# Router logits in the attention block: hi/lo weights packed into one stationary tile, summed by a fold matmul in place of the transpose

A Trainium2 kernel in raw Bass, reviewed for correctness before it was run.

## The reference

~~~python
import numpy as np
import jax
import jax.numpy as jnp
def _softmax(x, axis=-1):
    return jax.nn.softmax(x, axis=axis)
def _gelu(x):
    return jax.nn.gelu(x, approximate=True)
def _silu(x):
    return jax.nn.silu(x)
def _sigmoid(x):
    return jax.nn.sigmoid(x)
def _layernorm(x, axis=-1, eps=1e-05):
    m = jnp.mean(x, axis=axis, keepdims=True)
    v = jnp.var(x, axis=axis, keepdims=True)
    return (x - m) / jnp.sqrt(v + eps)
def _scatter_add(tgt, idx, src, axis=0):
    return tgt.at[idx].add(src)
def _segment_sum(src, seg, n):
    return jax.ops.segment_sum(src, seg, n)
kernel_name = 'mk_seq_postln_d1_jaxref_r4_80aa3b'
def setup_inputs(seed: int=0):
    np.random.seed(seed)
    _w = jnp.asarray
    def _L0_attn_setup():
        import jax, jax.numpy as jnp
        import numpy as np
        GROUP = 64
        MAX_REL = 32
        def _silu(x):
            return x * jax.nn.sigmoid(x)
        def _ln(x, w, b, eps=1e-05):
            m = x.mean(-1, keepdims=True)
            v = ((x - m) ** 2).mean(-1, keepdims=True)
            return (x - m) / jnp.sqrt(v + eps) * w + b
        def _rope(x):
            n, d = (x.shape[-2], x.shape[-1])
            half = d // 2
            pos = jnp.arange(n, dtype=x.dtype)
            inv_freq = 10000.0 ** (-jnp.arange(half, dtype=x.dtype) / half)
            sinusoid = pos[:, None] * inv_freq[None, :]
            sin, cos = (jnp.sin(sinusoid), jnp.cos(sinusoid))
            x1, x2 = (x[..., :half], x[..., half:])
            return jnp.concatenate([x1 * cos - x2 * sin, x2 * cos + x1 * sin], axis=-1)
        key = jax.random.key(seed)
        ks = jax.random.split(key, 8)
        B, N, D, QK, H = (4, 1024, 256, 64, 512)
        s = 0.02
        return {'x': jax.random.normal(ks[0], (B, N, D), dtype=jnp.float32), 'ln1_w': jnp.ones((D,), jnp.float32), 'ln1_b': jnp.zeros((D,), jnp.float32), 'Wqk': jax.random.normal(ks[1], (QK, D), jnp.float32) * s, 'bqk': jnp.zeros((QK,), jnp.float32), 'Wv': jax.random.normal(ks[2], (H, D), jnp.float32) * s, 'bv': jnp.zeros((H,), jnp.float32), 'Wg': jax.random.normal(ks[3], (H, D), jnp.float32) * s, 'bg': jnp.zeros((H,), jnp.float32), 'Wo': jax.random.normal(ks[4], (D, H), jnp.float32) * s, 'bo': jnp.zeros((D,), jnp.float32), 'ln2_w': jnp.ones((D,), jnp.float32), 'ln2_b': jnp.zeros((D,), jnp.float32), 'gamma': jax.random.normal(ks[5], (4, QK), jnp.float32) * 0.02, 'beta': jnp.zeros((4, QK), jnp.float32), 'pos_emb': jax.random.normal(ks[6], (2 * MAX_REL + 1,), jnp.float32)}
    _L0_attn_in = _L0_attn_setup()
    def _L0_ffn_setup():
        import jax, jax.numpy as jnp
        import numpy as np
        import math
        N_EMBD = 256
        HIDDEN = 4 * N_EMBD
        N_EXPERTS = 8
        TOP_K = 2
        B, T = (4, 512)
        def new_gelu(x):
            c = math.sqrt(2.0 / math.pi)
            return 0.5 * x * (1.0 + jnp.tanh(c * (x + 0.044715 * x * x * x)))
        def _moe_forward(x, Wfc_s, bfc_s, Wproj_s, bproj_s, Wr, Wfc, bfc, Wproj, bproj):
            Bb, Tt, C = x.shape
            xf = x.reshape(Bb * Tt, C)
            N = Bb * Tt
            shared = new_gelu(xf @ Wfc_s + bfc_s) @ Wproj_s + bproj_s
            logits = xf @ Wr
            probs = jax.nn.softmax(logits, axis=-1)
            topk_p, topk_i = jax.lax.top_k(probs, TOP_K)
            topk_p = topk_p / jnp.sum(topk_p, axis=-1, keepdims=True)
            gate = jnp.zeros((N, N_EXPERTS), dtype=xf.dtype)
            gate = gate.at[jnp.arange(N)[:, None], topk_i].add(topk_p)
            routed = jnp.zeros_like(xf)
            for e in range(N_EXPERTS):
                h = new_gelu(xf @ Wfc[e] + bfc[e]) @ Wproj[e] + bproj[e]
                routed = routed + h * gate[:, e:e + 1]
            return (shared + routed).reshape(Bb, Tt, C)
        key = jax.random.key(seed)
        ks = jax.random.split(key, 10)
        s = 0.02
        return {'x': jax.random.normal(ks[0], (B, T, N_EMBD), dtype=jnp.float32), 'Wfc_s': jax.random.normal(ks[1], (N_EMBD, HIDDEN), dtype=jnp.float32) * s, 'bfc_s': jnp.zeros((HIDDEN,), dtype=jnp.float32), 'Wproj_s': jax.random.normal(ks[2], (HIDDEN, N_EMBD), dtype=jnp.float32) * s, 'bproj_s': jnp.zeros((N_EMBD,), dtype=jnp.float32), 'Wr': jax.random.normal(ks[3], (N_EMBD, N_EXPERTS), dtype=jnp.float32) * s, 'Wfc': jax.random.normal(ks[4], (N_EXPERTS, N_EMBD, HIDDEN), dtype=jnp.float32) * s, 'bfc': jnp.zeros((N_EXPERTS, HIDDEN), dtype=jnp.float32), 'Wproj': jax.random.normal(ks[5], (N_EXPERTS, HIDDEN, N_EMBD), dtype=jnp.float32) * s, 'bproj': jnp.zeros((N_EXPERTS, N_EMBD), dtype=jnp.float32)}
    _L0_ffn_in = _L0_ffn_setup()
    _d = {'L0_attn_x': _L0_attn_in['x'], 'L0_attn_ln1_w': _L0_attn_in['ln1_w'], 'L0_attn_ln1_b': _L0_attn_in['ln1_b'], 'L0_attn_Wqk': _L0_attn_in['Wqk'], 'L0_attn_bqk': _L0_attn_in['bqk'], 'L0_attn_Wv': _L0_attn_in['Wv'], 'L0_attn_bv': _L0_attn_in['bv'], 'L0_attn_Wg': _L0_attn_in['Wg'], 'L0_attn_bg': _L0_attn_in['bg'], 'L0_attn_Wo': _L0_attn_in['Wo'], 'L0_attn_bo': _L0_attn_in['bo'], 'L0_attn_ln2_w': _L0_attn_in['ln2_w'], 'L0_attn_ln2_b': _L0_attn_in['ln2_b'], 'L0_attn_gamma': _L0_attn_in['gamma'], 'L0_attn_beta': _L0_attn_in['beta'], 'L0_attn_pos_emb': _L0_attn_in['pos_emb'], 'L0_ffn_Wfc_s': _L0_ffn_in['Wfc_s'], 'L0_ffn_bfc_s': _L0_ffn_in['bfc_s'], 'L0_ffn_Wproj_s': _L0_ffn_in['Wproj_s'], 'L0_ffn_bproj_s': _L0_ffn_in['bproj_s'], 'L0_ffn_Wr': _L0_ffn_in['Wr'], 'L0_ffn_Wfc': _L0_ffn_in['Wfc'], 'L0_ffn_bfc': _L0_ffn_in['bfc'], 'L0_ffn_Wproj': _L0_ffn_in['Wproj'], 'L0_ffn_bproj': _L0_ffn_in['bproj']}
    _x0 = _d['L0_attn_x']
    _d['L0_attn_x'] = jax.random.normal(jax.random.fold_in(jax.random.key(seed), 1), (8, 512, 256), dtype=_x0.dtype)
    del _x0
    return _d
def reference(L0_attn_x, L0_attn_ln1_w, L0_attn_ln1_b, L0_attn_Wqk, L0_attn_bqk, L0_attn_Wv, L0_attn_bv, L0_attn_Wg, L0_attn_bg, L0_attn_Wo, L0_attn_bo, L0_attn_ln2_w, L0_attn_ln2_b, L0_attn_gamma, L0_attn_beta, L0_attn_pos_emb, L0_ffn_Wfc_s, L0_ffn_bfc_s, L0_ffn_Wproj_s, L0_ffn_bproj_s, L0_ffn_Wr, L0_ffn_Wfc, L0_ffn_bfc, L0_ffn_Wproj, L0_ffn_bproj):
    def _L0_attn_ref(x, ln1_w, ln1_b, Wqk, bqk, Wv, bv, Wg, bg, Wo, bo, ln2_w, ln2_b, gamma, beta, pos_emb):
        import jax, jax.numpy as jnp
        import numpy as np
        GROUP = 64
        MAX_REL = 32
        def _silu(x):
            return x * jax.nn.sigmoid(x)
        def _ln(x, w, b, eps=1e-05):
            m = x.mean(-1, keepdims=True)
            v = ((x - m) ** 2).mean(-1, keepdims=True)
            return (x - m) / jnp.sqrt(v + eps) * w + b
        def _rope(x):
            n, d = (x.shape[-2], x.shape[-1])
            half = d // 2
            pos = jnp.arange(n, dtype=x.dtype)
            inv_freq = 10000.0 ** (-jnp.arange(half, dtype=x.dtype) / half)
            sinusoid = pos[:, None] * inv_freq[None, :]
            sin, cos = (jnp.sin(sinusoid), jnp.cos(sinusoid))
            x1, x2 = (x[..., :half], x[..., half:])
            return jnp.concatenate([x1 * cos - x2 * sin, x2 * cos + x1 * sin], axis=-1)
        b, n, d = x.shape
        G = GROUP
        x = _ln(x, ln1_w, ln1_b)
        qk = _silu(x @ Wqk.T + bqk)
        v = _silu(x @ Wv.T + bv)
        heads = qk[..., None, :] * gamma + beta
        quad_q, lin_q, quad_k, lin_k = (heads[..., i, :] for i in range(4))
        quad_q, lin_q, quad_k, lin_k = map(_rope, (quad_q, lin_q, quad_k, lin_k))
        g = n // G
        rs = lambda t: t.reshape(b, g, G, t.shape[-1])
        qq, lq, qkk, lk, vg = map(rs, (quad_q, lin_q, quad_k, lin_k, v))
        idx = jnp.arange(G)
        dist = jnp.clip(jnp.abs(idx[:, None] - idx[None, :]), 0, MAX_REL)
        bias = pos_emb[dist]
        quad_att = jnp.einsum('bgid,bgjd->bgij', qq, qkk) / G + bias
        attn = jax.nn.relu(quad_att) ** 2
        quad_out = jnp.einsum('bgij,bgje->bgie', attn, vg)
        lin_kv = jnp.einsum('bgnd,bgne->bde', lk, vg) / n
        lin_out = jnp.einsum('bgnd,bde->bgne', lq, lin_kv)
        qo = quad_out.reshape(b, n, -1)
        lo = lin_out.reshape(b, n, -1)
        gate = _silu(x @ Wg.T + bg)
        out = gate * (qo + lo)
        out = out @ Wo.T + bo
        return _ln(out, ln2_w, ln2_b)
    def _L0_ffn_ref(x, Wfc_s, bfc_s, Wproj_s, bproj_s, Wr, Wfc, bfc, Wproj, bproj):
        import jax, jax.numpy as jnp
        import numpy as np
        import math
        N_EMBD = 256
        HIDDEN = 4 * N_EMBD
        N_EXPERTS = 8
        TOP_K = 2
        B, T = (4, 512)
        def new_gelu(x):
            c = math.sqrt(2.0 / math.pi)
            return 0.5 * x * (1.0 + jnp.tanh(c * (x + 0.044715 * x * x * x)))
        def _moe_forward(x, Wfc_s, bfc_s, Wproj_s, bproj_s, Wr, Wfc, bfc, Wproj, bproj):
            Bb, Tt, C = x.shape
            xf = x.reshape(Bb * Tt, C)
            N = Bb * Tt
            shared = new_gelu(xf @ Wfc_s + bfc_s) @ Wproj_s + bproj_s
            logits = xf @ Wr
            probs = jax.nn.softmax(logits, axis=-1)
            topk_p, topk_i = jax.lax.top_k(probs, TOP_K)
            topk_p = topk_p / jnp.sum(topk_p, axis=-1, keepdims=True)
            gate = jnp.zeros((N, N_EXPERTS), dtype=xf.dtype)
            gate = gate.at[jnp.arange(N)[:, None], topk_i].add(topk_p)
            routed = jnp.zeros_like(xf)
            for e in range(N_EXPERTS):
                h = new_gelu(xf @ Wfc[e] + bfc[e]) @ Wproj[e] + bproj[e]
                routed = routed + h * gate[:, e:e + 1]
            return (shared + routed).reshape(Bb, Tt, C)
        return _moe_forward(x, Wfc_s, bfc_s, Wproj_s, bproj_s, Wr, Wfc, bfc, Wproj, bproj)
    x = L0_attn_x
    x = _layernorm(x + _L0_attn_ref(x, L0_attn_ln1_w, L0_attn_ln1_b, L0_attn_Wqk, L0_attn_bqk, L0_attn_Wv, L0_attn_bv, L0_attn_Wg, L0_attn_bg, L0_attn_Wo, L0_attn_bo, L0_attn_ln2_w, L0_attn_ln2_b, L0_attn_gamma, L0_attn_beta, L0_attn_pos_emb), axis=-1)
    x = _layernorm(x + _L0_ffn_ref(x, L0_ffn_Wfc_s, L0_ffn_bfc_s, L0_ffn_Wproj_s, L0_ffn_bproj_s, L0_ffn_Wr, L0_ffn_Wfc, L0_ffn_bfc, L0_ffn_Wproj, L0_ffn_bproj), axis=-1)
    return x
_drawn_inputs = setup_inputs
def setup_inputs(seed=0):
    import zlib
    import numpy as np
    out = dict(_drawn_inputs(seed))
    spreads = {'L0_attn_ln1_w': (1.0, 0.2),
     'L0_attn_ln1_b': (0.0, 0.1),
     'L0_attn_bqk': (0.0, 2.0),
     'L0_attn_bv': (0.0, 0.1),
     'L0_attn_bg': (0.0, 0.1),
     'L0_attn_bo': (0.0, 0.1),
     'L0_attn_ln2_w': (1.0, 0.2),
     'L0_attn_ln2_b': (0.0, 0.1),
     'L0_attn_beta': (0.0, 0.8),
     'L0_ffn_bfc_s': (0.0, 0.1),
     'L0_ffn_bproj_s': (0.0, 0.1),
     'L0_ffn_bfc': (0.0, 0.323),
     'L0_ffn_bproj': (0.0, 0.1)}
    factors = {'L0_attn_Wqk': 8.0, 'L0_attn_gamma': 8.0}
    for name, (base, spread) in spreads.items():
        noise = np.random.default_rng([zlib.crc32(name.encode()), seed]).standard_normal(out[name].shape)
        drawn = base * np.exp(spread * noise) if base else spread * noise
        out[name] = jnp.asarray(drawn.astype(out[name].dtype))
    for name, factor in factors.items():
        out[name] = (out[name] * factor).astype(out[name].dtype)
    return out
~~~

## The kernel before

This version passed the check below.

Parts that the change does not touch are left out, as marked.

~~~python
from contextlib import ExitStack
import numpy as np
import concourse.bass as bass
from concourse import mybir
F32 = mybir.dt.float32
F32R = mybir.dt.float32r
BF16 = mybir.dt.bfloat16
I32 = mybir.dt.int32
U32 = mybir.dt.uint32
ALU = mybir.AluOpType
ACT = mybir.ActivationFunctionType
AX = mybir.AxisListType.X
P = 128
B, T, D = 8, 512, 256
N = B * T
QK = 64
E = 512
G = 64
MAX_REL = 32
HID = 1024
NE = 8
KD = D // P
KE = E // P
KH = HID // P
TT = T // P
NT = N // P
S = 512
ST = S // P
HS = S // 2
HT = HS // P
SHARED = N // S
FIRST = SHARED - 4
UNITS = (2 * N - NE) // HS + NE
BIG = (UNITS - NE) // 2
SMALL = UNITS - 2 * BIG
assert SMALL >= NE
ROUTED = BIG + SMALL
assert ROUTED % 2 == 0
SLOTS = UNITS * HS
COLS = SLOTS // P
ROW = D + 2
EPS = 1e-5
LO = 32
BR = LO + 1
RSQRT_SEED = float(0x5F3759DF)
BQK, GQ, GK, BQ, BK, L1W, L1B, BG = 0, 2, 4, 6, 8, 10, 12, 14
NVEC = 18
# ... lines 48 to 85 left out
def moments(nc, link, st, mean, var, tmp):
    part = lambda i: st[:, :, i]
    nc.vector.tensor_tensor(mean, part(1), part(4), ALU.add)
    nc.vector.tensor_tensor(tmp, part(1), part(4), ALU.subtract)
    link(nc.vector.tensor_tensor(var, part(2), part(5), ALU.add))
    nc.vector.tensor_scalar(mean, mean, 0.5, None, ALU.mult)
# ... lines 92 to 94 left out
def build(nc, a, out):
    ctx = ExitStack()
    def sem(name):
        return ctx.enter_context(nc.semaphore(name))
    XHL = nc.dram_tensor("x1_parts", (B, P, 2 * KD * T), F32, kind="Internal").ap()
    X1D = nc.dram_tensor("x1_rows", (N, ROW), F32, kind="Internal").ap()
    RES = nc.dram_tensor("residual_sums", (N + S, D), F32, kind="Internal").ap()
    with ctx:
        keep = lambda n, s, t: ctx.enter_context(nc.sbuf_tensor("k_" + n, s, t))
        ident = keep("ident", [P, P], F32)
        ones2 = keep("ones2", [P, P], F32R)
        logits = keep("logits", [P, NT, NE], F32)
        wstage = keep("wstage", [P, 2, KD * HID], F32)
        SHW = 1 - FIRST % 2
# ... lines 109 to 117 left out
        bank = [ctx.enter_context(nc.psum_tensor(f"bank{i}", [P, 512], F32)) for i in range(8)]
        attention(nc, a, locals())
        experts(nc, a, out, locals())
def attention(nc, a, shared):
    ident, ones2, logits = (shared[k] for k in ("ident", "ones2", "logits"))
    wstage, wfc1, wpj1, bpj_raw, bpj = (shared[k] for k in ("wstage", "wfc1", "wpj1", "bpj_raw", "bpj"))
    xTh, xTl, uh, ld_xT = (shared[k] for k in ("xTh", "xTl", "uh", "ld_xT"))
    fc_mm, h_ev, hh_rd, hl_rd, pj_mm, bank = (shared[k] for k in ("fc_mm", "h_ev", "hh_rd", "hl_rd", "pj_mm", "bank"))
    bfc, SHW = shared["bfc"], shared["SHW"]
    XHL, X1D, RES = (shared[k] for k in ("XHL", "X1D", "RES"))
    with ExitStack() as ctx:
        sb = lambda n, s, t=F32: ctx.enter_context(nc.sbuf_tensor("s_" + n, s, t))
        sem = lambda n: ctx.enter_context(nc.semaphore(n))
        pair = lambda n, s: [sb(n + p, s, F32R) for p in "hl"]
        vec = sb("vec", [P, NVEC])
        rope = sb("rope", [P, 2, T])
        offs = sb("offs", [P, 2, T])
        bias = sb("bias", [P, G])
        ln2 = sb("ln2", [P, 2, D])
        wr = sb("wr", [P, KD, NE])
        wqk, wv, wg, wo = (pair(n, s) for n, s in (("wqk", [P, KD, P]), ("wv", [P, KD, E]),
                                                   ("wg", [P, KD, E]), ("wo", [P, KE, D])))
        wrh, wrl = pair("wr", [P, KD, NE])
        bv2 = sb("bv2", [P, E], F32R)
        bo2 = sb("bo2", [P, D], F32R)
        ones_raw = sb("ones_raw", [P, P])
        x_in = sb("x_in", [P, TT, D])
        x_res = sb("x_res", [P, TT, D])
        xn = sb("xn", [P, TT, D])
        xT = sb("xT", [P, KD, T])
        v = sb("v", [P, TT, E])
        qk = sb("qk", [P, 2, T])
        qkr = sb("qkr", [P, 2, T])
        heads = sb("heads", [P, 2, T])
        kT = sb("kT", [P, TT, P])
        att = sb("att", [P, TT, P])
        kvh, kvl = pair("kv", [P, E])
        lq = sb("lq", [P, T], F32R)
        u = sb("u", [P, KE, T])
        ul = sb("ul", [P, KE, T], F32R)
        z = sb("z", [P, TT, D])
        lgT = sb("lgT", [P, T])
        x1 = sb("x1", [P, TT, D])
        x1T = sb("x1T", [P, KD, T])
        x1h, x1l = pair("x1", [P, KD, T])
        st = sb("st", [P, 2 * TT, 6])
        mean = sb("mean", [P, 2 * TT])
# ... lines 165 to 173 left out
        raw_bv, raw_bo = raw[0:BR, 3584:3584 + E], shared["bpj_raw"][1 - SHW]
        ld_v0, ld_c0, ld_c1, ld_c = sem("norm_consts_loaded"), sem("bias_rows_loaded"), sem("rope_loaded"), sem("consts_loaded")
        ld_w = [sem(f"{n}_loaded") for n in ("wqk", "wv", "wg", "wo")]
        ld_x, ld_r = sem("x_loaded"), sem("residual_loaded")
        ld_s = sem("shared_weights_loaded")
        filled = sem("spare_rows_filled")
        wh_rd, wl_rd, split_s = sem("weights_hi_ready"), sem("weights_lo_ready"), sem("shared_weights_split")
        dve_own, scale_rd = sem("vector_own"), sem("scales_ready")
        xn_ready, xT_mm, xT_ev, xTh_rd, xTl_rd = (sem(n) for n in ("xn_ready", "xT_transposed", "xT_evacuated", "xTh_ready", "xTl_ready"))
        v_mm, v_ev, q_mm, q_ev, qkr_rd, heads_rd = (sem(n) for n in ("v_product", "v_ready", "qk_product", "qk_ready", "qk_roped", "heads_ready"))
        o_mm, o_ev, g_mm, g_ev = (sem(n) for n in ("o_product", "o_evacuated", "gate_product", "gate_ready"))
        lqh_rd, lql_rd, lq_rd, kvl_rd = (sem(n) for n in ("lin_q_hi_ready", "lin_q_lo_ready", "lin_q_lo_moved", "kv_lo_ready"))
        kT_mm, kT_ev, sc_mm, att_rd, kv_mm, kv_ev = (sem(n) for n in ("kT_transposed", "kT_ready", "scores_product", "att_ready", "kv_product", "kv_ready"))
        u_mm, u_ml, uh_rd, ul_rd = (sem(n) for n in ("u_product", "u_gated", "uh_ready", "ul_ready"))
        res_rd, res_used, x1_rd, x1T_mm, x1T_ev, lt_mm, lt_ev, lg_mm, lg_ev = (sem(n) for n in (
            "residual_ready", "residual_used", "x1_ready", "x1T_transposed", "x1T_evacuated", "logits_product", "logits_evacuated",
            "logits_transposed", "logits_ready"))
        x1h_rd, x1l_rd, sh_st, x1_st = (sem(n) for n in ("x1h_ready", "x1l_ready", "parts_stored", "x1_stored"))
        tab_rd, zeroed = sem("tables_ready"), sem("bias_tiles_zeroed")
        block = ctx.enter_context(nc.Block())
        x_view = a["x"].rearrange("(b t p) d -> b p t d", b=B, p=P)
        x1_view = X1D[:, 0:D].rearrange("(b t p) d -> b p t d", b=B, p=P)
        res_view = RES[0:N, :].rearrange("(b t p) d -> b p t d", b=B, p=P)
        CONSTS = 6
        def stages(b):
            is_main, ahead = (not is_int(b) or b < B), (not is_int(b) or b < B - 1)
            return is_main, ahead, not is_int(b) or 1 <= b <= B, not is_int(b) or 2 <= b <= B + 1
        def steps(engine, step, last_in_loop=B - 1, end=B + 2):
            for b in range(3):
                step(b)
            with engine.Fori(3, last_in_loop) as b:
                step(b)
            for b in range(last_in_loop, end):
                step(b)
        def bidx(ap, b):
            return ap[bass.ds(b, 1)].rearrange("b p t d -> (b p) t d")
        weights, raws = (wqk, wv, wg, wo), (raw_qk, raw_v, raw_g, raw_o)
        @block.sync
        def _(sp):
            sp.dma_start(x_in[:, :, :], bidx(x_view, 0)).then_inc(ld_x, 16)
            def load(done, *pairs):
                for dst, src in pairs:
                    sp.dma_start(dst, src).then_inc(done, 16)
            load(ld_v0, (vec[:, :], a["vec"]), (ident[:, :], a["ident"]))
            load(ld_w[0], (raw_qk, a["wqk"]))
            load(ld_w[1], (raw_v, a["wv"]))
            load(ld_c0, (raw_bv, a["rows"][:, 0, :]), (raw_bo[:, :], a["rows"][:, 1, 0:D]), (ones_raw[:, :], a["ones"]))
            load(ld_c1, (rope[:, :, :], a["rope"]))
            load(ld_w[2], (raw_g, a["wg"]))
            sp.wait_ge(xn_ready, 1)
            sp.dma_start(x_in[:, :, :], bidx(x_view, 1)).then_inc(ld_x, 16)
            load(ld_w[3], (raw_o, a["wo"]))
            load(ld_c, (ln2[:, :, :], a["ln2"]), (wr[:, :, :], a["wr"]),
                 (bfc[SHW][:, :], a["bfc"][NE]), (bpj_raw[SHW][:, :], a["bproj"][NE]))
            skew = a["ext"][G - 1:G - 1 + (2 * G - 2) * G].rearrange("(j n) -> j n", n=2 * G - 2)[:, 0:G]
            for h in range(2):
                sp.dma_start(bias[h * G:(h + 1) * G, :], skew).then_inc(ld_c, 16)
            def first_parts(n):
                done, dst = (((g_mm, 4 * B), (xTh[:, :, :], xTl[:, :, :])), ((o_mm, 2 * B), (uh[:, 0:KD, :], uh[:, KD:, :])))[n]
                sp.wait_ge(*done)
                sp.wait_ge(sh_st, 32 * (B - 2))
                for q in range(2):
                    sp.dma_start(dst[q].bitcast(F32), XHL[n].rearrange("p (q k n) -> q p k n", q=2, k=KD)[q]).then_inc(ld_xT[n], 16)
            def step(b):
                main, ahead, o, last = stages(b)
                if is_int(b) and b >= B:
                    first_parts(b - B)
                if o:
                    need(sp, res_used, b - 1)
                    sp.dma_start(x_res[:, :, :], bidx(x_view, b - 1)).then_inc(ld_r, 16)
                c = b - 2
                if last:
                    sp.wait_ge(x1_rd, c + 1)
                    sp.dma_start(bidx(x1_view, c), x1[:, :, :]).then_inc(x1_st, 16)
# ... lines 248 to 255 left out
                if last:
                    dst = XHL[bass.ds(c, 1)].rearrange("b p n -> (b p) n")
                    sp.wait_ge(x1h_rd, 2 * c + 2)
                    sp.dma_start(dst[:, 0:KD * T], x1h[:, :, :].bitcast(F32).rearrange("p k n -> p (k n)")).then_inc(sh_st, 16)
                    sp.wait_ge(x1l_rd, 2 * c + 2)
                    sp.dma_start(dst[:, KD * T:], x1l[:, :, :].bitcast(F32).rearrange("p k n -> p (k n)")).then_inc(sh_st, 16)
                if is_int(b) and b == 0:
                    sp.wait_ge(ld_c, 16 * CONSTS)
                    sp.dma_start(RES[N:, :].rearrange("(p r) d -> p r d", p=P),
                                 ln2[:, 0:1, :].to_broadcast([P, ST, D])).then_inc(filled, 16)
                if is_int(b) and b == 0:
                    sp.wait_ge(wl_rd, 4)
                    sp.dma_start(wstage[:, :, :], a["wall"][NE]).then_inc(ld_s, 16)
            steps(sp, step, B - 2)
            sp.wait_ge(x1_st, 32 * B)
            sp.wait_ge(sh_st, 32 * B)
            sp.wait_ge(filled, 16)
        @block.gpsimd
        def _(pool):
            for tile in (bv2, bo2, *bpj):
                nc.gpsimd.memset(tile[:, :].bitcast(F32), 0.0).then_inc(zeroed, 1)
            nc.gpsimd.memset(lgT[:, :], 0.0)
            nc.gpsimd.memset(att[:, :, :], 0.0).then_inc(tab_rd, 1)
            pool.wait_ge(ld_s, 16)
            for c in range(2):
                w = (wfc1, wpj1)[c]
                src = wstage[:, c, :].rearrange("p (k n) -> p k n", k=w[0].shape[1])
                nc.gpsimd.tensor_scalar(w[0][:, :, :], src, 1.0, 0.0, ALU.mult, ALU.add).then_inc(split_s, 1)
                pool.wait_ge(split_s, 2 * c + 1)
                nc.gpsimd.tensor_tensor(w[1][:, :, :], src, w[0][:, :, :].bitcast(F32), ALU.subtract).then_inc(split_s, 1)
            pool.wait_ge(split_s, 4)
        @block.scalar
        def _(act):
            copy = lambda o, i: nc.scalar.activation(o, i, ACT.Copy)
            def weights_hi(n):
                act.wait_ge(ld_w[n], 16)
                copy(weights[n][0][:], raws[n]).then_inc(wh_rd, 1)
            def x_transposed(b):
                for c in range(KD):
                    act.wait_ge(xT_mm, 2 * b + c + 1)
                    nc.scalar.activation(xT[:, c, :], bank[(7, 0)[c]][:, :], ACT.Identity, scale=vec[:, L1W + c:L1W + c + 1],
                                         bias=vec[:, L1B + c:L1B + c + 1]).then_inc(xT_ev, 1)
                for c in range(KD):
                    act.wait_ge(xT_ev, 2 * b + c + 1)
                    copy(xTh[:, c, :], xT[:, c, :]).then_inc(xTh_rd, 1)
            def normed(o, i, k, done):
                for t in range(TT):
# ... lines 303 to 305 left out
            def expert_chunk(j):
# ... lines 307 to 310 left out
                need(act, pj_mm, j - 3)
                copy(e_hh[j % 4], e_h[j % 2]).then_inc(hh_rd, 1)
            def beside(*chunks):
                for j in chunks:
                    expert_chunk(j)
            def step(b):
                main, ahead, o, last = stages(b)
                at = lambda n: is_int(b) and b == n
                def keys():
                    act.wait_ge(heads_rd, 2 * b + 2)
                    copy(lq[QK:P, :], heads[QK:P, 0, :]).then_inc(lqh_rd, 1)
                    act.wait_ge(kT_mm, b + 1)
                    copy(kT[:, :, :].rearrange("p t (o n) -> p t o n", o=2),
                         bank[4][:, :].rearrange("p (t o n) -> p t o n", t=TT, o=2)[:, :, 1:2, :].to_broadcast([P, TT, 2, QK])).then_inc(kT_ev, 1)
                if main:
# ... lines 326 to 337 left out
                if not is_int(b) or b >= 3:
                    act.wait_ge(lg_mm, b - 2)
                    copy(logits[:, bass.ds((b - 3) * TT, TT), :], bank[7][:, :].rearrange("p (t n) -> p t n", t=TT)[:, :, 0:NE]).then_inc(lg_ev, 1)
                if last:
                    act.wait_ge(scale_rd, b + 2)
# ... lines 343 to 368 left out
                if last:
                    for k in range(KD):
                        act.wait_ge(x1T_mm, 2 * c + k + 1)
                        need(act, x1l_rd, 2 * (c - 1) + k + 1)
                        copy(x1T[:, k, :], bank[4 + k][:, :]).then_inc(x1T_ev, 1)
                    need(act, sh_st, 32 * c)
                    for k in range(KD):
                        act.wait_ge(x1T_ev, 2 * c + k + 1)
                        copy(x1h[:, k, :], x1T[:, k, :]).then_inc(x1h_rd, 1)
                if main:
                    for m in range(KE):
                        act.wait_ge(u_ml, 4 * b + m + 1)
                        copy(uh[:, m, :], u[:, m, :]).then_inc(uh_rd, 1)
                if at(B):
                    beside(2)
                if at(B + 1):
                    beside(6)
                if last:
                    act.wait_ge(lt_mm, c + 1)
                    copy(lgT[0:NE, :], bank[7][0:NE, :]).then_inc(lt_ev, 1)
                if at(B):
                    beside(3, 4, 5)
            weights_hi(0)
            act.wait_ge(scale_rd, 1)
            normed(xn, x_in, 0, xn_ready)
            act.wait_ge(ld_v0, 32)
            x_transposed(0)
            for n in (1, 2, 3):
                weights_hi(n)
            steps(act, step, end=B + 3)
        @block.vector
        def _(dve):
            link = Links(dve, dve_own)
            tt = nc.vector.tensor_tensor
            stt = nc.vector.scalar_tensor_tensor
            def norm(o, i, k):
                return nc.vector.tensor_scalar(o, i, mean[:, k:k + 1], rs[:, k:k + 1], ALU.subtract, ALU.mult)
            def rstd(lo, hi):
                moments(nc, link, st[:, lo:hi, :], mean[:, lo:hi], var[:, lo:hi], tmp[:, lo:hi])
# ... lines 408 to 416 left out
            def xT_rest(b):
                for c in range(KD):
                    dve.wait_ge(xTh_rd, 2 * b + c + 1)
                    tt(xTl[:, c, :], xT[:, c, :], xTh[:, c, :].bitcast(F32), ALU.subtract).then_inc(xTl_rd, 1)
            def bias_rows(dst, src):
                link(nc.vector.tensor_copy(dst, src))
                tt(dst[LO:BR], src[LO:BR], dst[LO:BR].bitcast(F32), ALU.subtract).then_inc(tab_rd, 1)
            def beside(*chunks):
                for j in chunks:
                    dve.wait_ge(hh_rd, j + 1)
                    tt(e_hl[j % 4], e_h[j % 2], e_hh[j % 4].bitcast(F32), ALU.subtract).then_inc(hl_rd, 1)
            def step(b):
                main, ahead, o, last = stages(b)
# ... lines 430 to 458 left out
                if o:
# ... lines 460 to 466 left out
                    for t in range(TT):
                        stt(z[:, t, :], yo[t], mean[:, TT + t:TT + t + 1], ln2[:, 0, :], ALU.subtract, ALU.mult).then_inc(o_ev, 1)
                    dve.wait_ge(o_ev, 4 * b)
                    dve.wait_ge(res_rd, b)
# ... lines 471 to 473 left out
                if main:
                    dve.wait_ge(lqh_rd, b + 1)
                    tt(qkr[QK:P, 1, :], heads[QK:P, 0, :], lq[QK:P, :].bitcast(F32), ALU.subtract).then_inc(lql_rd, 1)
                    if is_int(b) and b == 0:
                        dve.wait_ge(ld_c, 16 * CONSTS)
                    dve.wait_ge(sc_mm, b + 1)
                    sc = bank[5][:, :].rearrange("p (t n) -> p t n", t=TT)
# ... lines 481 to 489 left out
                    dve.wait_ge(kv_ev, b + 1)
                    stt(kvl[:, :], bank[6][:, :], 1.0 / T, kvh[:, :].bitcast(F32), ALU.mult, ALU.subtract).then_inc(kvl_rd, 1)
                if ahead:
                    xT_rest(b + 1)
                def x1_rest():
                    for k in range(KD):
                        dve.wait_ge(x1h_rd, 2 * c + k + 1)
                        tt(x1l[:, k, :], x1T[:, k, :], x1h[:, k, :].bitcast(F32), ALU.subtract).then_inc(x1l_rd, 1)
                def rest(m):
                    dve.wait_ge(uh_rd, 4 * b + m + 1)
                    tt(ul[:, m, :], u[:, m, :], uh[:, m, :].bitcast(F32), ALU.subtract).then_inc(ul_rd, 1)
                if main:
                    for m in range(KE):
# ... lines 503 to 518 left out
            def weights_lo(n):
                dve.wait_ge(wh_rd, n + 1)
                tt(weights[n][1][:], raws[n], weights[n][0][:].bitcast(F32), ALU.subtract).then_inc(wl_rd, 1)
            weights_lo(0)
            xT_rest(0)
            weights_lo(1)
            dve.wait_ge(ld_c0, 48)
            nc.vector.tensor_copy(ones2[:, :], ones_raw[:, :])
            dve.wait_ge(zeroed, 4)
            bias_rows(bv2[0:BR, :], raw_bv)
            weights_lo(2)
            dve.wait_ge(ld_v0, 32)
            dve.wait_ge(ld_c1, 16)
            for k, c in enumerate((BQ, BK)):
                link(nc.vector.tensor_scalar(offs[:, k, :], rope[:, 0, :], vec[:, c:c + 1], None, ALU.mult))
                link(stt(offs[:, k, :], rope[:, 1, :], vec[:, c + 1:c + 2], offs[:, k, :], ALU.mult, ALU.add))
            step(0)
            weights_lo(3)
            bias_rows(bo2[0:BR, :], raw_bo[:, :])
            dve.wait_ge(ld_c, 16 * CONSTS)
            bias_rows(bpj[SHW][0:BR, :], bpj_raw[SHW][:, :])
            link(nc.vector.tensor_copy(wrh[:, :, :], wr[:, :, :]))
            tt(wrl[:, :, :], wr[:, :, :], wrh[:, :, :].bitcast(F32), ALU.subtract).then_inc(tab_rd, 1)
            step(1)
            step(2)
            with dve.Fori(3, B - 1) as b:
                link.enter(b, 3, STEP_LINKS)
                step(b)
                link.leave()
            link.end(B - 4)
            for b in range(B - 1, B + 2):
                step(b)
        @block.tensor
        def _(pe):
            mm, tr = nc.tensor.matmul, nc.tensor.transpose
            def three(o, wh, wl, xh, xl, start, stop):
                mm(o, wh, xl, start=start, stop=False)
                mm(o, wl, xh, start=False, stop=False)
                return mm(o, wh, xh, start=False, stop=stop)
            def transposes(src, banks, done):
                for c in range(KD):
                    for t in range(TT):
                        last = tr(bank[banks[c]][:, t * P:(t + 1) * P], src[:, t, c * P:(c + 1) * P], ident[:, :])
                    last.then_inc(done, 1)
            def fc(j):
                if j == 0:
                    pe.wait_ge(ld_xT[0], 32)
                    pe.wait_ge(split_s, 4)
                    pe.wait_ge(tab_rd, 5)
                need(pe, h_ev, j - 1)
                rows = slice(j * P, (j + 1) * P)
                for k in range(KD):
                    last_i = three(bank[j % 2][:, :], wfc1[0][:, k, rows], wfc1[1][:, k, rows], xTh[:, k, :], xTl[:, k, :],
                                   k == 0, k == KD - 1)
                last_i.then_inc(fc_mm, 1)
            def proj(j):
                pe.wait_ge(hl_rd, j + 1)
                for t in range(TT):
                    out = bank[2 + t // 2][:, t % 2 * D:t % 2 * D + D]
                    cols = slice(t * P, (t + 1) * P)
                    if j == 0:
                        mm(out, ones2[:, :], bpj[SHW][:, :], start=t % 2 == 0, stop=False, skip_group_check=True)
                    for p, (hs, w) in enumerate(((e_hh, 1), (e_hl, 0), (e_hh, 0))):
                        last_i = mm(out, hs[j % 4][:, cols], wpj1[w][:, j, :], start=False, stop=j == KH - 1 and p == 2,
                                    skip_group_check=True)
                last_i.then_inc(pj_mm, 1)
            def beside(*chunks):
# ... lines 586 to 589 left out
            def step(b):
# ... lines 591 to 595 left out
                if main:
# ... lines 597 to 601 left out
                    for k in range(KD):
                        last_i = three(bank[5][:, :], wqk[0][:, k, :], wqk[1][:, k, :], xTh[:, k, :], xTl[:, k, :], k == 0, k == KD - 1)
                    last_i.then_inc(q_mm, 1)
                    if at(0):
                        pe.wait_ge(wl_rd, 2)
                        pe.wait_ge(tab_rd, 2)
                    for t in range(TT):
                        if t:
                            need(pe, u_ml, 4 * (b - 1) + t)
                        cols = slice(t * P, (t + 1) * P)
                        mm(bank[t][:, :], ones2[:, :], bv2[:, :], start=True, stop=False)
                        for k in range(KD):
                            last_i = three(bank[t][:, :], xTh[:, k, cols], xTl[:, k, cols], wv[0][:, k, :], wv[1][:, k, :],
                                           False, k == KD - 1)
                        last_i.then_inc(v_mm, 1)
                if not is_int(b) or b >= 3:
                    pe.wait_ge(lt_ev, b - 2)
                    for t in range(TT):
                        last_i = tr(bank[7][:, t * P:(t + 1) * P], lgT[:, t * P:(t + 1) * P], ident[:, :])
                    last_i.then_inc(lg_mm, 1)
                if o:
                    if at(1):
                        pe.wait_ge(wl_rd, 4)
                        pe.wait_ge(tab_rd, 3)
                    pe.wait_ge(ul_rd, 4 * b)
                    for t in range(TT):
                        if t == 2:
                            need(pe, lg_ev, c)
                        cols = slice(t * P, (t + 1) * P)
                        out = bank[6 + t // 2][:, t % 2 * D:t % 2 * D + D]
                        mm(out, ones2[:, :], bo2[:, :], start=True, stop=False)
                        for m in range(KE):
                            last_i = three(out, uh[:, m, cols], ul[:, m, cols], wo[0][:, m, :], wo[1][:, m, :], False, m == KE - 1)
                        if t % 2:
                            last_i.then_inc(o_mm, 1)
                def keys_and_scores():
                    need(pe, u_ml, 4 * b)
                    pe.wait_ge(heads_rd, 2 * b + 1)
                    for t in range(TT):
                        last_i = tr(bank[4][:, t * P:(t + 1) * P], heads[:, 1, t * P:(t + 1) * P], ident[:, :])
                    last_i.then_inc(kT_mm, 1)
                    pe.wait_ge(heads_rd, 2 * b + 2)
                    for t in range(TT):
                        cols = slice(t * P, (t + 1) * P)
                        last_i = mm(bank[5][:, cols], heads[0:QK, 1, cols], heads[0:QK, 0, cols], start=True, stop=True)
                    last_i.then_inc(sc_mm, 1)
                def gate():
                    if at(0):
                        pe.wait_ge(wl_rd, 3)
                    for m in range(KE):
                        pe.wait_ge(v_ev, 4 * b + m + 1)
                        rows = slice(m * P, (m + 1) * P)
                        for k in range(KD):
                            last_i = three(bank[m][:, :], wg[0][:, k, rows], wg[1][:, k, rows], xTh[:, k, :], xTl[:, k, :],
                                           k == 0, k == KD - 1)
                        last_i.then_inc(g_mm, 1)
                if main:
# ... lines 659 to 662 left out
                    for t in range(TT):
                        last_i = mm(bank[6][:, :], kT[:, t, :], v[:, t, :], start=t == 0, stop=t == TT - 1)
                    last_i.then_inc(kv_mm, 1)
                if ahead:
# ... lines 667 to 679 left out
                if main:
                    pe.wait_ge(kvl_rd, b + 1)
                    pe.wait_ge(lq_rd, 16 * b + 16)
                    for m in range(KE):
# ... lines 684 to 688 left out
                        out = bank[1 + m]
                        mm(out[:, :], kvh[:, rows], lq[:, :], start=True, stop=False)
                        mm(out[:, :], kvl[:, rows], lq[:, :], start=False, stop=False)
                        for t in range(TT):
                            cols = slice(t * P, (t + 1) * P)
                            last_i = mm(out[:, cols], v[:, t, rows], att[:, t, :], start=False, stop=t == TT - 1)
                        last_i.then_inc(u_mm, 1)
                if at(B):
                    beside(2)
                if at(B + 1):
                    beside(6)
                if last:
                    if at(2):
                        pe.wait_ge(tab_rd, 5)
                    pe.wait_ge(x1l_rd, 2 * c + 2)
                    if ahead:
                        pe.wait_ge(xT_ev, 2 * (b + 1) + 1)
                    if at(B):
                        pe.wait_ge(o_ev, 4 * B)
                    if at(B + 1):
                        pe.wait_ge(lg_ev, c)
                    for k in range(KD):
                        last_i = three(bank[7][0:NE, :], wrh[:, k, :], wrl[:, k, :], x1h[:, k, :], x1l[:, k, :], k == 0, k == KD - 1)
                    last_i.then_inc(lt_mm, 1)
                if at(B):
                    beside(3, 4, 5)
                if at(B + 2):
                    for j in (5, 6, 7):
                        proj(j)
            pe.wait_ge(ld_v0, 32)
            pe.wait_ge(xn_ready, 1)
            transposes(xn, (7, 0), xT_mm)
            steps(pe, step, end=B + 3)
STEP_LINKS, BLOCK_LINKS, SMALL_LINKS = 33, 10, 6
def experts(nc, a, out, shared):
    ident, ones2, logits = (shared[k] for k in ("ident", "ones2", "logits"))
    wstage, wfc1, wpj1, bfc, bpj_raw, bpj = (shared[k] for k in ("wstage", "wfc1", "wpj1", "bfc", "bpj_raw", "bpj"))
    xTh, xTl, uh, ld_xT = (shared[k] for k in ("xTh", "xTl", "uh", "ld_xT"))
    fc_mm, h_ev, hh_rd, hl_rd, pj_mm, bank = (shared[k] for k in ("fc_mm", "h_ev", "hh_rd", "hl_rd", "pj_mm", "bank"))
    XHL, X1D, RES = (shared[k] for k in ("XHL", "X1D", "RES"))
    with ExitStack() as ctx:
        sb = lambda n, s, t=F32: ctx.enter_context(nc.sbuf_tensor("s_" + n, s, t))
        sem = lambda n: ctx.enter_context(nc.semaphore(n))
        SHW = shared["SHW"]
# ... lines 733 to 744 left out
        RING = 4
# ... lines 746 to 777 left out
        ld_tri = sem("masks_loaded")
        ld_c, gates_rd, gates_st = sem("route_consts_loaded"), sem("gates_ready"), sem("gates_stored")
        ld_w = [sem(f"expert_{n}_loaded") for n in ("fc", "pj")]
        ld_b, ld_xb, ld_y = [sem(f"expert_biases_loaded{i}") for i in range(2)], sem("slots_loaded"), [sem(f"results_loaded{i}") for i in range(B)]
# ... lines 782 to 798 left out
        PLAIN = [("fc", j) for j in range(KH)]
        FIRST_T = PLAIN[0:6] + [("T", 0), ("T", 1)] + PLAIN[6:8]
        LATE = range(FIRST + ROUTED, SHARED + ROUTED)
        WITH_T = PLAIN[0:4] + [("T", 0)] + PLAIN[4:6] + [("T", 1)] + PLAIN[6:8]
# ... lines 803 to 812 left out
        PIECES = [("sum", (0, 1)), ("statistics", (0, 1)), ("rstd", (0, 1)), ("sum", (2, 3)), ("statistics", (2, 3)), ("rstd", (2, 3)),
                  ("statistics", (4,)), ("statistics", (5,)), ("rstd", (4, 5)), ("statistics", (6,)), ("rstd", (6,)),
                  ("statistics", (7,)), ("rstd", (7,))]
        AFTER = [(1, 0), (1, 2), (1, 3), (1, 5), (1, 6), (1, 7), (2, 2), (3, 2), (3, 3), (3, 4), (3, 5)]
        SUMS = {(LATE[0] + n, j): piece for (n, j), piece in zip(AFTER, PIECES)}
        NORMS = {(LATE[0] + n, j): b for b, (n, j) in enumerate([(1, 5), (1, 6), (2, 1), (2, 3), (3, 5), (3, 6), (3, 7)])}
        assert len(LATE) == 4 and FIRST == 4
        HOT = 2 * NT // KH
# ... lines 821 to 836 left out
        def _(sp):
            def parts(n, i):
                src = XHL[bass.ds(n, 1)].rearrange("b p (q n) -> (b p) q n", q=2)
                for q, dst in enumerate((xh, xl)):
                    sp.dma_start(dst[i][:, :, :].bitcast(F32).rearrange("p k n -> p (k n)"), src[:, q, :]).then_inc(ld_xT[i], 16)
            sp.dma_start(cst[:, :], a["route"]).then_inc(ld_c, 16)
            sp.dma_start(tri[:, :, :], a["tri"]).then_inc(ld_tri, 16)
            for n in range(2, FIRST):
# ... lines 845 to 912 left out
        def _(act):
# ... lines 914 to 950 left out
            def normed(b):
                act.wait_ge(st_rd, [b in rows_ for kind, rows_ in PIECES if kind == "rstd"].index(True) + 1)
                for t in range(TT):
                    at = b * TT + t
# ... lines 955 to 965 left out
        def _(dve):
# ... lines 967 to 971 left out
            def shifted_logits():
                link(red(cnt[:, 0, :], logits[:, :, :], AX, ALU.max))
                tt(rt[0][:, :, :], logits[:, :, :].rearrange("p t e -> p e t"), per_expert(cnt[:, 0, :]), ALU.subtract).then_inc(d_rd, 1)
            def probabilities():
                dve.wait_ge(e_rd, 1)
# ... lines 977 to 1070 left out
            def split_piece(r, i, piece, small):
# ... lines 1072 to 1080 left out
                else:
                    link(nc.vector.tensor_copy(w[0], src))
                tt(w[1], src, w[0].bitcast(F32), ALU.subtract).then_inc(w_rd[c], 1)
            def slots_meta(r, i, small):
                nt = size(r, small)
# ... lines 1086 to 1096 left out
                link(nc.vector.tensor_copy(bpj[i][0:BR, :], bpj_raw[i][:, :]))
                tt(bpj[i][LO:BR, :], bpj_raw[i][LO:BR, :], bpj[i][LO:BR, :].bitcast(F32), ALU.subtract).then_inc(bpj_rd, 1)
            def masks():
                dve.wait_ge(ld_tri, 16)
# ... lines 1101 to 1144 left out
            def tokens(n, i, plan, bank0, r=None, r_next=None, small=False):
                for k, (kind, j) in enumerate(plan):
                    cols = slice(0, P * (ST if r is None else size(r, small)))
                    if kind == "T":
                        cols = slice(0, size(r_next, small) * P)
                        dve.wait_ge(xh_rd, r_next * 2 + j + 1)
                        tt(xl[1 - i][:, j, cols], fcb[(bank0 + k) % 4][:, cols], xh[1 - i][:, j, cols].bitcast(F32), ALU.subtract).then_inc(xl_rd, 1)
                        continue
                    dve.wait_ge(hh_rd, n * KH + j + 1)
                    tt(hl[j % RING][:, cols], h[j % 2][:, cols], hh[j % RING][:, cols].bitcast(F32), ALU.subtract).then_inc(hl_rd, 1)
                    if is_int(n) and n == 1 and (n, j) in beside:
                        beside[n, j]()
# ... lines 1157 to 1181 left out
            probabilities()
            dve.wait_ge(ld_c, 16)
            order(counted, dve)
            shared_result(LATE[-1], LATE[-1] % 2)
# ... lines 1186 to 1192 left out
        def _(pe):
# ... lines 1194 to 1225 left out
            def tokens(n, i, plan, bank0, r=None, r_next=None, small=False):
                w = buffer(n, i, r)
                before = PLAIN if r is None else FIRST_T if is_int(r) and r == 0 else WITH_T
                for k, (kind, j) in enumerate(plan):
# ... lines 1230 to 1264 left out
                    if is_int(n) and n == 1 and j == 4:
# ... lines 1266 to 1269 left out
                        mm(c[:, 0:NE * NT], trib[:, 0, :], both[:, :], start=True, stop=True)
                        mm(c[:, NE * NT:], trib[:, 1, :], both[:, :], start=True, stop=True).then_inc(cum_mm, 1)
                    if j >= 2:
                        project(n, i, j - 2, r, small)
# ... lines 1274 to 1292 left out
KEY = 0
MOST = N // HS
FULL = KEY + NE
BEFORE = FULL + MOST
BLOCK = BEFORE + NE * NE
TOK = BLOCK + BIG
IOTA = TOK + NT
SPARE = IOTA + P + COLS
ROW_NO = SPARE + COLS
CODE = ROW_NO + 1
GO_ON = CODE + 2 * NT
# ... lines 1304 to 1324 left out
def layout(i):
    f = {k: np.asarray(v) for k, v in i.items()}
    A, F = "L0_attn_", "L0_ffn_"
# ... lines 1328 to 1346 left out
    return {"x": f[A + "x"].reshape(N, D), "vec": vec, "wqk": wqk, "wv": chunks(f[A + "Wv"].T), "wg": chunks(f[A + "Wg"].T),
            "wo": chunks(f[A + "Wo"].T), "rows": rows, "ext": np.tile(ext, G),
            "ln2": np.repeat(np.stack([f[A + "ln2_w"], f[A + "ln2_b"]])[None], P, 0), "wr": chunks(f[F + "Wr"]),
            "wall": wall, "bfc": bfc, "bproj": bproj}
def kernel(**inputs):
# ... lines 1352 to 1355 left out
    aps = {k: nc.dram_tensor(k, v.shape, mybir.dt.from_np(v.dtype), kind="ExternalInput").ap() for k, v in arrays.items()}
    out = nc.dram_tensor("out", (N, D), F32, kind="ExternalOutput").ap()
# ... lines 1358 to 1361 left out
~~~

## The change

The router product used three matmuls per K chunk, each filling only eight PE columns. The rewrite packs the high and low weight parts side by side in `wr_parts`, so one pass over `x1h` yields both partial products on 16 rows, and a second matmul adds the `x1l` term. The transpose back to token rows becomes a matmul with `fold`, two stacked 8x8 identities, which transposes and adds the two halves at once. `fold` is zeroed on GpSimd and filled by two small DMAs from `ident`.

~~~diff
--- before.py
+++ after.py
@@ -136,9 +136,10 @@
         ln2 = sb("ln2", [P, 2, D])
         wr = sb("wr", [P, KD, NE])
         wqk, wv, wg, wo = (pair(n, s) for n, s in (("wqk", [P, KD, P]), ("wv", [P, KD, E]),
                                                    ("wg", [P, KD, E]), ("wo", [P, KE, D])))
-        wrh, wrl = pair("wr", [P, KD, NE])
+        wr_parts = sb("wr_parts", [P, KD, 2 * NE], F32R)
+        fold = sb("fold", [P, NE])
         bv2 = sb("bv2", [P, E], F32R)
         bo2 = sb("bo2", [P, D], F32R)
         ones_raw = sb("ones_raw", [P, P])
         x_in = sb("x_in", [P, TT, D])
@@ -193,9 +194,9 @@
         block = ctx.enter_context(nc.Block())
         x_view = a["x"].rearrange("(b t p) d -> b p t d", b=B, p=P)
         x1_view = X1D[:, 0:D].rearrange("(b t p) d -> b p t d", b=B, p=P)
         res_view = RES[0:N, :].rearrange("(b t p) d -> b p t d", b=B, p=P)
-        CONSTS = 6
+        CONSTS = 8
         def stages(b):
             is_main, ahead = (not is_int(b) or b < B), (not is_int(b) or b < B - 1)
             return is_main, ahead, not is_int(b) or 1 <= b <= B, not is_int(b) or 2 <= b <= B + 1
         def steps(engine, step, last_in_loop=B - 1, end=B + 2):
@@ -225,8 +226,11 @@
             load(ld_w[3], (raw_o, a["wo"]))
             load(ld_c, (ln2[:, :, :], a["ln2"]), (wr[:, :, :], a["wr"]),
                  (bfc[SHW][:, :], a["bfc"][NE]), (bpj_raw[SHW][:, :], a["bproj"][NE]))
             skew = a["ext"][G - 1:G - 1 + (2 * G - 2) * G].rearrange("(j n) -> j n", n=2 * G - 2)[:, 0:G]
+            sp.wait_ge(tab_rd, 1)
+            for q in range(2):
+                sp.dma_start(fold[q * NE:(q + 1) * NE, :], a["ident"][0:NE, 0:NE]).then_inc(ld_c, 16)
             for h in range(2):
                 sp.dma_start(bias[h * G:(h + 1) * G, :], skew).then_inc(ld_c, 16)
             def first_parts(n):
                 done, dst = (((g_mm, 4 * B), (xTh[:, :, :], xTl[:, :, :])), ((o_mm, 2 * B), (uh[:, 0:KD, :], uh[:, KD:, :])))[n]
@@ -274,8 +278,9 @@
         def _(pool):
             for tile in (bv2, bo2, *bpj):
                 nc.gpsimd.memset(tile[:, :].bitcast(F32), 0.0).then_inc(zeroed, 1)
             nc.gpsimd.memset(lgT[:, :], 0.0)
+            nc.gpsimd.memset(fold[:, :], 0.0)
             nc.gpsimd.memset(att[:, :, :], 0.0).then_inc(tab_rd, 1)
             pool.wait_ge(ld_s, 16)
             for c in range(2):
                 w = (wfc1, wpj1)[c]
@@ -384,9 +389,9 @@
                 if at(B + 1):
                     beside(6)
                 if last:
                     act.wait_ge(lt_mm, c + 1)
-                    copy(lgT[0:NE, :], bank[7][0:NE, :]).then_inc(lt_ev, 1)
+                    copy(lgT[0:2 * NE, :], bank[7][0:2 * NE, :]).then_inc(lt_ev, 1)
                 if at(B):
                     beside(3, 4, 5)
             weights_hi(0)
             act.wait_ge(scale_rd, 1)
@@ -536,10 +541,10 @@
             weights_lo(3)
             bias_rows(bo2[0:BR, :], raw_bo[:, :])
             dve.wait_ge(ld_c, 16 * CONSTS)
             bias_rows(bpj[SHW][0:BR, :], bpj_raw[SHW][:, :])
-            link(nc.vector.tensor_copy(wrh[:, :, :], wr[:, :, :]))
-            tt(wrl[:, :, :], wr[:, :, :], wrh[:, :, :].bitcast(F32), ALU.subtract).then_inc(tab_rd, 1)
+            link(nc.vector.tensor_copy(wr_parts[:, :, 0:NE], wr[:, :, :]))
+            tt(wr_parts[:, :, NE:], wr[:, :, :], wr_parts[:, :, 0:NE].bitcast(F32), ALU.subtract).then_inc(tab_rd, 1)
             step(1)
             step(2)
             with dve.Fori(3, B - 1) as b:
                 link.enter(b, 3, STEP_LINKS)
@@ -616,9 +621,9 @@
                         last_i.then_inc(v_mm, 1)
                 if not is_int(b) or b >= 3:
                     pe.wait_ge(lt_ev, b - 2)
                     for t in range(TT):
-                        last_i = tr(bank[7][:, t * P:(t + 1) * P], lgT[:, t * P:(t + 1) * P], ident[:, :])
+                        last_i = mm(bank[7][:, t * P:t * P + NE], lgT[:, t * P:(t + 1) * P], fold[:, :], start=True, stop=True)
                     last_i.then_inc(lg_mm, 1)
                 if o:
                     if at(1):
                         pe.wait_ge(wl_rd, 4)
@@ -707,9 +712,10 @@
                         pe.wait_ge(o_ev, 4 * B)
                     if at(B + 1):
                         pe.wait_ge(lg_ev, c)
                     for k in range(KD):
-                        last_i = three(bank[7][0:NE, :], wrh[:, k, :], wrl[:, k, :], x1h[:, k, :], x1l[:, k, :], k == 0, k == KD - 1)
+                        mm(bank[7][0:2 * NE, :], wr_parts[:, k, :], x1h[:, k, :], start=k == 0, stop=False)
+                        last_i = mm(bank[7][0:NE, :], wr_parts[:, k, 0:NE], x1l[:, k, :], start=False, stop=k == KD - 1)
                     last_i.then_inc(lt_mm, 1)
                 if at(B):
                     beside(3, 4, 5)
                 if at(B + 2):
~~~

## The check

The check is the build for the chip, then a run in the instruction-level simulator with its race detector on. The run must end, and the outputs must be finite and agree with the reference within bounds. The ways it can end:

A. it passes
B. a data race: two accesses to the same memory (SBUF, PSUM or DRAM) that nothing orders, a PSUM bank conflict among them
C. a semaphore race: a wait that different increments can meet, or an increment or clear that is not ordered with a wait and can change what the wait sees
D. deadlock or hang: instructions wait on each other for ever, whether the build finds the cycle, the simulator stops, or the run times out
E. NaN or inf turns up in an output or on the way
F. wrong values: finite, but they differ from the reference by more than the check allows
G. a read of memory that was never written or still holds another tile's data, or an access out of bounds
H. the build refuses the kernel: no space, an operand or instruction that the hardware rules do not allow, or a check of the builder such as low-precision accumulation
I. the chip stops the program with an error

## The review, before the run

**Fill of `fold` (least trusted).** Pool zeroes it with `nc.gpsimd.memset(fold[:, :], 0.0)`. The next instruction is `nc.gpsimd.memset(att[:, :, :], 0.0).then_inc(tab_rd, 1)`. SP then runs `sp.wait_ge(tab_rd, 1)` and overwrites rows 0:16 by DMA. The wait is meant to stand for Pool's increment.

`tab_rd` has two producers:
- Pool increments it once, after `att`.
- DVE increments it four times: `bias_rows` for `bv2`, `bo2` and `bpj[SHW]`, then the low half of `wr_parts`.

The question is whether DVE's first increment can come before Pool's. Before `bias_rows(bv2...)`, DVE waits for weights, `xTh_rd`, `ld_c0` and `dve.wait_ge(zeroed, 4)`. The four `zeroed` increments come from `bv2`, `bo2` and the two `bpj` tiles, all ahead of the `lgT`, `fold` and `att` memsets. In the visible code nothing orders Pool's `tab_rd` increment before DVE's first.

SP's other waits do not help. `xn_ready` comes from ACT and involves no Pool work. DVE's `bv2` work needs only loads that SP issued earlier, so its increment is not ordered after the SP wait either.

The value 1 can therefore be met by Pool or by DVE. If DVE meets it, the fold DMA is unordered with the memset, which could erase the identity. On likely timing Pool finishes its few small memsets long before DVE reaches `bv2`, so values would probably be right. A race detector judges order rather than luck.

The older waits on `tab_rd` are sound. `pe.wait_ge(tab_rd, 2)` needs both first increments, and DVE's second comes only after `step(0)`, which depends on PE work behind that wait. The waits for 3 and 5 need every increment up to that point.

**`ld_c` count.** Four loads, two fold halves and two bias halves make 8, matching `CONSTS = 8`. Every wait on `ld_c` in the attention block asks for the full 128.

**PE read of `fold`.** PE passes `tab_rd` 5 at step 2. The fifth increment follows DVE's full `ld_c` wait, so the fold DMAs have landed before the first fold matmul at step 3.

**Deadlock.** Pool's memsets wait on nothing, so SP's new wait always clears.

**`lgT`.** ACT now writes rows 0:16; the rest stays zero from Pool's memset, ordered through `tab_rd` 5 and `lt_mm`. PE reads the previous trip's contents before issuing the `lt_mm` that allows ACT to overwrite them. No NaN enters, because all 128 rows of `lgT` and `fold` are written.

**Bank 7 accumulation.** At k=0 the 16-row matmul starts the group; the 8-row matmul adds to rows 0:8; k=1 adds to both. The Trainium skill's "PSUM — Partial Sum Buffer" page says a first matmul clears bits per bank and 32-partition quadrant. Both outputs lie in quadrant 0, so no partial sum is lost. The stop covers rows 0:8 of a group begun on 0:16. The u product similarly stops on a subset of its columns, though a check kept per partition could object.

**Fold output.** It writes columns `t * P:t * P + NE`, exactly those that the `logits` copy reads. `lt_ev`, `lg_mm` and `lg_ev` still guard bank 7 as before.

**Shapes and dtypes.** A [128,16] fp32r stationary with a [128,512] moving operand gives [16,512]. fp32 `lgT` with fp32 `fold` gives [128,8], and fp32 matmuls already exist in the scores. `wr_parts` is written as F32R by DVE, with `link` between the high and low halves.

**Numerics.** The terms are the same three products; only the order of addition changes. A top-2 flip is unlikely.

**Space.** The net growth is 32 bytes per partition for `fold`.

Chances: A 0.17, B 0.12, C 0.58, D 0.01, E 0.01, F 0.03, G 0.01, H 0.05, I 0.02.

Forecast: C

## The result

The version failed with a semaphore race.

~~~text
SemaphoreRace: DVE (I-748) increments semaphore 166:tables_ready from 1 to 2 and is not ordered after SP (I-70)'s wait for it >= 1, which can be met by Pool (I-214) (incremented it to 1) and also by this update: on hardware the wait may pass after either.
~~~

## The repair

A later version passed the same check. Against the failing version:

~~~diff
--- before.py
+++ after.py
@@ -184,19 +184,19 @@
         v_mm, v_ev, q_mm, q_ev, qkr_rd, heads_rd = (sem(n) for n in ("v_product", "v_ready", "qk_product", "qk_ready", "qk_roped", "heads_ready"))
         o_mm, o_ev, g_mm, g_ev = (sem(n) for n in ("o_product", "o_evacuated", "gate_product", "gate_ready"))
         lqh_rd, lql_rd, lq_rd, kvl_rd = (sem(n) for n in ("lin_q_hi_ready", "lin_q_lo_ready", "lin_q_lo_moved", "kv_lo_ready"))
         kT_mm, kT_ev, sc_mm, att_rd, kv_mm, kv_ev = (sem(n) for n in ("kT_transposed", "kT_ready", "scores_product", "att_ready", "kv_product", "kv_ready"))
         u_mm, u_ml, uh_rd, ul_rd = (sem(n) for n in ("u_product", "u_gated", "uh_ready", "ul_ready"))
         res_rd, res_used, x1_rd, x1T_mm, x1T_ev, lt_mm, lt_ev, lg_mm, lg_ev = (sem(n) for n in (
             "residual_ready", "residual_used", "x1_ready", "x1T_transposed", "x1T_evacuated", "logits_product", "logits_evacuated",
             "logits_transposed", "logits_ready"))
         x1h_rd, x1l_rd, sh_st, x1_st = (sem(n) for n in ("x1h_ready", "x1l_ready", "parts_stored", "x1_stored"))
-        tab_rd, zeroed = sem("tables_ready"), sem("bias_tiles_zeroed")
+        tab_rd, zeroed, fold_zeroed = sem("tables_ready"), sem("bias_tiles_zeroed"), sem("fold_zeroed")
         block = ctx.enter_context(nc.Block())
         x_view = a["x"].rearrange("(b t p) d -> b p t d", b=B, p=P)
         x1_view = X1D[:, 0:D].rearrange("(b t p) d -> b p t d", b=B, p=P)
         res_view = RES[0:N, :].rearrange("(b t p) d -> b p t d", b=B, p=P)
         CONSTS = 8
         def stages(b):
             is_main, ahead = (not is_int(b) or b < B), (not is_int(b) or b < B - 1)
             return is_main, ahead, not is_int(b) or 1 <= b <= B, not is_int(b) or 2 <= b <= B + 1
         def steps(engine, step, last_in_loop=B - 1, end=B + 2):
@@ -221,19 +221,19 @@
             load(ld_c0, (raw_bv, a["rows"][:, 0, :]), (raw_bo[:, :], a["rows"][:, 1, 0:D]), (ones_raw[:, :], a["ones"]))
             load(ld_c1, (rope[:, :, :], a["rope"]))
             load(ld_w[2], (raw_g, a["wg"]))
             sp.wait_ge(xn_ready, 1)
             sp.dma_start(x_in[:, :, :], bidx(x_view, 1)).then_inc(ld_x, 16)
             load(ld_w[3], (raw_o, a["wo"]))
             load(ld_c, (ln2[:, :, :], a["ln2"]), (wr[:, :, :], a["wr"]),
                  (bfc[SHW][:, :], a["bfc"][NE]), (bpj_raw[SHW][:, :], a["bproj"][NE]))
             skew = a["ext"][G - 1:G - 1 + (2 * G - 2) * G].rearrange("(j n) -> j n", n=2 * G - 2)[:, 0:G]
-            sp.wait_ge(tab_rd, 1)
+            sp.wait_ge(fold_zeroed, 1)
             for q in range(2):
                 sp.dma_start(fold[q * NE:(q + 1) * NE, :], a["ident"][0:NE, 0:NE]).then_inc(ld_c, 16)
             for h in range(2):
                 sp.dma_start(bias[h * G:(h + 1) * G, :], skew).then_inc(ld_c, 16)
             def first_parts(n):
                 done, dst = (((g_mm, 4 * B), (xTh[:, :, :], xTl[:, :, :])), ((o_mm, 2 * B), (uh[:, 0:KD, :], uh[:, KD:, :])))[n]
                 sp.wait_ge(*done)
                 sp.wait_ge(sh_st, 32 * (B - 2))
                 for q in range(2):
@@ -272,20 +272,20 @@
                     sp.dma_start(wstage[:, :, :], a["wall"][NE]).then_inc(ld_s, 16)
             steps(sp, step, B - 2)
             sp.wait_ge(x1_st, 32 * B)
             sp.wait_ge(sh_st, 32 * B)
             sp.wait_ge(filled, 16)
         @block.gpsimd
         def _(pool):
             for tile in (bv2, bo2, *bpj):
                 nc.gpsimd.memset(tile[:, :].bitcast(F32), 0.0).then_inc(zeroed, 1)
+            nc.gpsimd.memset(fold[:, :], 0.0).then_inc(fold_zeroed, 1)
             nc.gpsimd.memset(lgT[:, :], 0.0)
-            nc.gpsimd.memset(fold[:, :], 0.0)
             nc.gpsimd.memset(att[:, :, :], 0.0).then_inc(tab_rd, 1)
             pool.wait_ge(ld_s, 16)
             for c in range(2):
                 w = (wfc1, wpj1)[c]
                 src = wstage[:, c, :].rearrange("p (k n) -> p k n", k=w[0].shape[1])
                 nc.gpsimd.tensor_scalar(w[0][:, :, :], src, 1.0, 0.0, ALU.mult, ALU.add).then_inc(split_s, 1)
                 pool.wait_ge(split_s, 2 * c + 1)
                 nc.gpsimd.tensor_tensor(w[1][:, :, :], src, w[0][:, :, :].bitcast(F32), ALU.subtract).then_inc(split_s, 1)
             pool.wait_ge(split_s, 4)
~~~

## Which parts matter

Each of these was run through the same check:

- only the part of the repair at lines 193 to 193 (from `tab_rd, zeroed = sem("tables_ready"), sem("bias_tiles_zeroed")`) of the failing version: failed with a semaphore race, as before
- the repair without its part at lines 230 to 230 (from `sp.wait_ge(tab_rd, 1)`) of the failing version: failed with a semaphore race, as before
- the repair without its part at lines 281 to 282 (from `nc.gpsimd.memset(lgT[:, :], 0.0)`) of the failing version: deadlocked ("DeadlockException: Deadlock detected! / simulate(): machine quiescent with 13 timeline(s) still parked — deadlock: /   core 0 I-1792: parked on SemWait { wait: SyncWait { sync_type: semaphore, id: 146, ant_name: Some("att_ready"), wait_mode: sem_ge_imm, wait_value: Some(1), wait_reg: None }, receive_overhead_ns: 12 }")

## Why

The fault is the new wait `sp.wait_ge(tab_rd, 1)` ahead of the two DMAs into `fold`. It is meant to say that Pool has finished zeroing `fold`. The semaphore `tab_rd` (printed as `tables_ready`) does not carry that meaning at the value 1.

Two engines increment it. Pool does so once: `nc.gpsimd.memset(att[:, :, :], 0.0).then_inc(tab_rd, 1)`. In the printed code DVE does so four times: `bias_rows` for `bv2`, `bo2` and `bpj[SHW]`, then the subtraction into `wr_parts[:, :, NE:]`.

DVE's first increment is held by `dve.wait_ge(zeroed, 4)`. Pool makes those four increments in its loop over `(bv2, bo2, *bpj)`, before the memsets of `lgT`, `fold` and `att`. So DVE may finish the `bv2` rows while Pool is still in the later memsets. The increment that reaches 1 can be Pool's or DVE's, and in the second case SP's wait says nothing about `fold`.

In the simulated run Pool came first. The tool prints that Pool (I-214) brought the semaphore to 1 and that DVE (I-748) took it from 1 to 2. As the update from 1 to 2 is the first after Pool's, it is DVE's first in code order, the one for `bv2`. Nothing orders it after SP's wait, so the tool says that "on hardware the wait may pass after either".

The older waits escape this. `pe.wait_ge(tab_rd, 2)` needs Pool's increment and DVE's first, because DVE's second stands after `step(0)`, which needs PE work behind that wait. The waits for 3 and 5 then count on from there, DVE's increments being in DVE order.

The repair has three parts:

- **Declaration** of `fold_zeroed`. Alone it changes nothing: that run failed with the same race.
- **SP's wait** becomes `sp.wait_ge(fold_zeroed, 1)`. Without this part the race remained, although Pool already zeroed `fold` earlier and incremented the new semaphore. Moving the memset forward is therefore no cure by itself.
- **Pool's increment**: `nc.gpsimd.memset(fold[:, :], 0.0).then_inc(fold_zeroed, 1)`. Without this part the run deadlocked.

In that deadlock, SP's order is four `ld_c` loads, the wait on `fold_zeroed`, two `fold` DMAs, two `bias` DMAs. With no increment from Pool, SP stops after 4 × 16 = 64. In `step(0)` DVE has `dve.wait_ge(ld_c, 16 * CONSTS)`, which is 128, ahead of the scores work. DVE waits for SP's four missing DMAs, and SP waits for an increment that no instruction makes. The printed I-1792, parked on `att_ready` at 1, fits as a consequence; its engine and the lines that produce `att_rd` are not shown.

The repair cures the cause rather than hiding it. `fold_zeroed` has one producer, which increments it once, on the very instruction whose completion SP needs. Placing the memset before that of `lgT` is bundled with the increment; whether the move matters by itself was not run, and by the code it need not.

The packed `wr_parts`, the 16-row product in `bank[7]`, the fold matmul and `CONSTS = 8` are not at fault: the repaired version keeps them and passes.

No run shows whether DVE would come first under another timing, or what values would then result.

## On a chip

It could do harm on a chip: if DVE's increment released SP first, the DMAs into `fold` could land before or during Pool's memset, which could zero parts of the identities and give wrong router logits. That rests on the code and on the Trainium skill's "Trainium Architecture — The Big Picture", which says that engines synchronise only through semaphores and calls unsynchronised access to one memory a real hazard. In the simulated run Pool came first, and how likely the other order is on hardware is not shown.

## The review in hindsight

The review forecast C and named the wait, the semaphore and both producing engines that the tool later printed. The deciding step was to list every increment of `tab_rd` and ask which could come first: "In the visible code nothing orders Pool's `tab_rd` increment before DVE's first." It closed the tempting escape by placing the four `zeroed` increments before the later memsets, so DVE's wait on them proves nothing about `fold`.

It also checked whether another SP wait supplied the order, and found that `xn_ready` involves no Pool work. It kept the older waits on the same semaphore apart from the new one with a reason for each, and the passing repair leaves those waits as they were.

Its remark that Pool would probably come first matches the run, where Pool made the increment to 1. The doubts it kept about the stop flag on part of the 16-row group are settled by the repair, which passes with that code unchanged. No real flaw shows in the argument.

## What to carry to other kernels

When a new wait is put on an existing semaphore, list every instruction that increments it, and ask which of them could bring it to the awaited value first. An older wait for a higher count can be sound while a new wait for a lower count on the same semaphore is not. Where one particular event must have happened, give it its own semaphore, put the increment on the instruction that does the work, and change producer and waiter together: here one without the other left the race or deadlocked.
